# A change to a kernel

A Trainium2 kernel in raw Bass. Each change is traced through the code before it is run; then its result is given, and at the end why.

## The inputs

The reference program's inputs, by name, type and shape:

~~~text
x: float32 [8, 112, 256]
ctx_768: float32 [8, 375, 192]
g_xattn: float32 [1]
g_ffn: float32 [1]
L0_xattn_Wq: float32 [256, 256]
L0_xattn_bq: float32 [256]
L0_xattn_Wk: float32 [192, 256]
L0_xattn_bk: float32 [256]
L0_xattn_Wv: float32 [192, 256]
L0_xattn_bv: float32 [256]
L0_xattn_Wo: float32 [256, 256]
L0_xattn_bo: float32 [256]
L0_ffn_wg: float32 [256, 8]
L0_ffn_W: float32 [8, 256, 256]
L0_ffn_b: float32 [8, 256]
~~~

## The kernel

This version passes the check below. Parts that the changes do not touch are left out, as marked.

~~~python
from contextlib import ExitStack
import concourse.bass as bass
from concourse import mybir
F32 = mybir.dt.float32
BF16 = mybir.dt.bfloat16
I32 = mybir.dt.int32
ALU = mybir.AluOpType
ACT = mybir.ActivationFunctionType
AX = mybir.AxisListType
B, NQ, D = 8, 112, 256
NK, DC = 375, 192
H, HD = 16, 16
E, CAP = 8, 112
SLOTS = E * CAP
EPS = 1e-5
SCALE = HD ** -0.5
KC = DC // 2
CHUNKS = [(0, 128), (128, 128), (256, NK - 256)]
NCH = len(CHUNKS)
G = H // 4
UNITS = G * NCH
QC = NK
KQ = NK + NQ
K_PART = (0, 0, 0, 1, 1, 2)
Q_PART = (0, 1, 2, 0, 1, 0)
PROD = HD * len(K_PART)
FAR = 4096
RING = 3
AT_K1, AT_Q1, AT_SPLIT1 = (1, 2), (3, 4), 5
FIRST_HEADS = 1
AT_V2, AT_V2E = (6, 7), 9
AT_MAXT = 10
AT_ROUTE = 3
EARLY = 3
LAST = B - 1
ROW = 2 * D + 2
X1, GATE, TOKEN = D, 2 * D, 2 * D + 1
def heads_of(unit):
    at = 2 * (unit - FIRST_HEADS)
    return range(max(at, 0), min(at + 2, H))
def build(nc, x, ctxT, gx, gf, wq, bq, wk, wv, wo, bo, wg, wT, be, out):
    slots = nc.dram_tensor("slots", (SLOTS, ROW), F32).ap()
    out_rows = out.rearrange("b n d -> (b n) d")
    with ExitStack() as stack:
        def sb(name, shape, dt=F32):
            return stack.enter_context(nc.sbuf_tensor(name, shape, dt))
        def sem(name):
            return stack.enter_context(nc.semaphore(name))
# ... lines 49 to 52 left out
        wo_sb = sb("wo_sb", [128, 2, D])
        bo_sb = sb("bo_sb", [NQ, D])
        tbo = sb("tbo", [NQ, D])
        wg_sb = sb("wg_sb", [128, 2, E])
        wT_sb = sb("wT_sb", [128, E, 2, D])
        be_sb = sb("be_sb", [NQ, E, D])
        gate_sb = sb("gate_sb", [NQ, 2])
        tanh_sb = sb("tanh_sb", [NQ, 2])
        ident = sb("ident", [128, 128])
        ones_row = sb("ones_row", [1, NQ])
        k_pad = sb("k_pad", [128, NK], BF16)
        half = sb("half", [NQ, B])
        before = sb("before", [NQ, NQ], BF16)
        every = sb("every", [NQ, NQ], BF16)
        expert_no = sb("expert_no", [NQ, B, E])
        x_sb = sb("x_sb", [NQ, B, D])
        rows = sb("rows", [NQ, B, ROW])
# ... lines 70 to 79 left out
        q6 = sb("q6", [128, RING, H, NQ], BF16)
        v_sb = sb("v_sb", [128, RING, NCH, H, 32])
        nmax = sb("nmax", [NQ, H])
        mparts = sb("mparts", [H, 3, NQ], BF16)
        mrest = sb("mrest", [H, NQ])
        prob = sb("prob", [128, 2, 4 * NQ])
        pvT = sb("pvT", [128, NQ * G])
        rden = sb("rden", [128, NQ * G // 32])
        onT = sb("onT", [128, NQ * 2])
        onorm = sb("onorm", [128, 2, NQ])
        st2 = sb("st2", [NQ, B, 6])
        mv2 = sb("mv2", [NQ, B, 2])
        ve2 = sb("ve2", [NQ, B])
        rs2 = sb("rs2", [NQ, B])
        x2T = sb("x2T", [128, B, 2, NQ])
# ... lines 95 to 98 left out
        maskb = sb("maskb", [NQ, B, E], BF16)
        shifted = sb("shifted", [NQ, B, E])
        expd = sb("expd", [NQ, B, E])
# ... lines 102 to 110 left out
        sc = [stack.enter_context(nc.psum_tensor(f"sc{i}", [128, 512], F32)) for i in range(2)]
        stp = [stack.enter_context(nc.psum_tensor(f"stp{i}", [128, 512], F32)) for i in range(2)]
        pj = [stack.enter_context(nc.psum_tensor(f"pj{i}", [128, 512], F32)) for i in range(2)]
        pv = stack.enter_context(nc.psum_tensor("pv", [128, 512], F32))
        misc = stack.enter_context(nc.psum_tensor("misc", [128, 512], F32))
# ... lines 116 to 126 left out
        s_ident = sem("identity_ready")
# ... lines 128 to 133 left out
        s_rstd = sem("rstd_ready")
# ... lines 135 to 147 left out
        s_ve = sem("v_ready")
        s_sc = sem("scores_in_psum")
        s_max = sem("max_taken")
        s_mT = sem("maxT_in_psum")
        s_mh = sem("max_hi_ready")
        s_mp = sem("max_parts_ready")
        s_mrow = sem("max_rows_laid")
        s_st = sem("scoresT_in_psum")
        s_p = sem("probs_ready")
        s_pv = sem("pv_in_psum")
        s_on = sem("normalised")
        s_op = sem("wo_product_in_psum")
        s_x1 = sem("x1_ready")
        s_outx = sem("x1_in_out")
        s_xn2 = sem("xn2_ready")
        s_wg = sem("wg_loaded")
        s_wT = sem("experts_loaded")
        s_x2T = sem("x2T_in_psum")
        s_x2Te = sem("x2T_ready")
# ... lines 167 to 170 left out
        s_shift = sem("shifted_ready")
        s_exp = sem("router_exp_ready")
        s_place = sem("places_in_psum")
        s_slot = sem("slots_ready")
# ... lines 175 to 182 left out
        s_be = sem("expert_biases_loaded")
        s_res = sem("result_ready")
        s_out = sem("out_stored")
        s_chain = sem("vector_chain")
        s_pchain = sem("gpsimd_chain")
        class Seen:
            def __init__(self):
                self.n = {}
# ... lines 191 to 199 left out
        def turns(eng, seen, step):
            for t in range(2):
                step(t, t)
            settle(eng, seen)
            with eng.Fori(0, (B - 2) // RING) as i:
                for k in range(RING):
                    step(2 + k, 2 + k + RING * i)
                settle(eng, seen)
            for t in range(B, B + 2):
                step(t, t)
        def front(t):
            return t < B
        def maxima(t):
            return 1 <= t <= B
        def attention(t):
            return t >= 2
        block = stack.enter_context(nc.Block())
        @block.sync
        def _(sp):
# ... lines 219 to 228 left out
            def lay_rows(b, part):
                laid = s_k60 if b == 0 else s_k6
                sp.wait_ge(s_parts, seen(s_parts))
                for j in range(len(K_PART)):
                    at = slice(HD * j, HD * (j + 1))
                    if K_PART[j] == part:
                        sp.dma_start(k6[at, b % RING, :, :],
                                     parts[:, b % RING, part, :, 0:NK]).then_inc(laid, 16)
                    if Q_PART[j] == part:
                        sp.dma_start(q6[at, b % RING, :, :],
                                     parts[:, b % RING, part, :, QC:KQ]).then_inc(laid, 16)
            def step(t, tb):
                if 2 <= t < B:
                    sp.dma_start(ctx_sb[0:KC, t % RING, :, :],
                                 ctx_b[:, bass.ds(tb, 1), :, :]).then_inc(s_ctx, 16)
                if maxima(t):
                    lay_rows(t - 1, 1)
                    lay_rows(t - 1, 2)
                if front(t):
                    lay_rows(t, 0)
                if t == B:
                    sp.wait_ge(s_empty, seen(s_empty))
                    sp.dma_start(slots.rearrange("(e c) d -> c e d", e=E), xin[:, :, :])\
                      .then_inc(s_cleared, 16)
            turns(sp, seen, step)
            out_v = out.rearrange("b n d -> n b d")
            for lo, hi in ((0, LAST), (LAST, B)):
                sp.wait_ge(s_x1, seen(s_x1))
                sp.dma_start(out_v[:, lo:hi, :], rows[:, lo:hi, X1:X1 + D]).then_inc(s_outx, 16)
            sp.wait_ge(s_scat, seen(s_scat, 16 * B))
            for e in range(E):
                sp.dma_start(xin[:, e, :], slots[e * CAP:(e + 1) * CAP, :]).then_inc(s_xin[e], 16)
        @block.tensor
        def _(pe):
            seen = Seen()
            pe.wait_ge(s_ident, seen(s_ident, 3))
            def turn_xn(lo, hi, bank):
                for b in range(lo, hi):
                    pe.wait_ge(s_xn, seen(s_xn))
                    for c in range(2):
                        at = (2 * (b - lo) + c) * NQ
                        mm = pe.transpose(bank[:, at:at + NQ], xn[:, b, c * 128:(c + 1) * 128],
                                          ident[0:NQ, 0:NQ])
                mm.then_inc(s_xnT, 1)
# ... lines 273 to 294 left out
            def project_kq(t, tb, m):
                for c in range(2):
                    project_k(t, m, c)
                for c in range(2):
                    project_q(t, tb, m, c)
# ... lines 300 to 307 left out
            def scores(b3, h):
                pe.wait_ge(s_max, seen(s_max))
                pe.matmul(sc[h % 2][0:NQ, 0:NK], q6[0:PROD, b3, h, :], k6[0:PROD, b3, h, :],
                          start=True, stop=True).then_inc(s_sc, 1)
            def scores_T(b3, n):
                g, c = divmod(n, NCH)
                k0, kn = CHUNKS[c]
                for j in range(4):
                    h = 4 * g + j
                    mm = pe.matmul(stp[n % 2][0:kn, j * NQ:(j + 1) * NQ],
                                   k6[:, b3, h, k0:k0 + kn], q6[:, b3, h, :], start=True, stop=True)
                mm.then_inc(s_st, 1)
            def probs_v(b3, n):
                g, c = divmod(n, NCH)
                kn = CHUNKS[c][1]
                pe.wait_ge(s_p, seen(s_p))
                for j in range(4):
                    mm = pe.matmul(pv[32 * j:32 * j + 32, g * NQ:(g + 1) * NQ],
                                   v_sb[0:kn, b3, c, 4 * g + j, :],
                                   prob[0:kn, n % 2, j * NQ:(j + 1) * NQ],
                                   start=(c == 0), stop=(c == NCH - 1), tile_position=(0, 32 * j))
                if n == UNITS - 1:
                    mm.then_inc(s_pv, 1)
            def turn_xn2(b):
                pe.wait_ge(s_xn2, seen(s_xn2))
                for c in range(2):
                    mm = pe.transpose(sc[b % 2][:, c * NQ:(c + 1) * NQ],
                                      rows[:, b, c * 128:(c + 1) * 128], ident[0:NQ, 0:NQ])
                mm.then_inc(s_x2T, 1)
            def logits(b):
                pe.wait_ge(s_x2Te, seen(s_x2Te))
                for c in range(2):
                    mm = pe.matmul(pj[0][0:NQ, b * E:(b + 1) * E], x2T[:, b, c, :], wg_sb[:, c, :],
                                   start=(c == 0), stop=(c == 1))
                if b >= LAST - 1:
                    mm.then_inc(s_lg, 1)
            def places(lo, hi):
                pe.wait_ge(s_mask, seen(s_mask))
                for b in range(hi - 1):
                    at = max(lo, b + 1)
                    pe.matmul(pj[1][0:NQ, (at - lo) * E:(hi - lo) * E], every[:, :],
                              maskb[:, b:b + 1, :].to_broadcast([NQ, hi - at, E]),
                              start=(b == 0), stop=False, skip_group_check=True)
                pe.matmul(pj[1][0:NQ, 0:(hi - lo) * E], before[:, :], maskb[:, lo:hi, :],
                          start=False, stop=True, skip_group_check=True).then_inc(s_place, 1)
            def lead_in(t, tb):
                project_kq(t, tb, 1)
                if t == 0:
                    pe.wait_ge(s_wv, seen(s_wv, 16))
                for n in (2, 0, 1):
                    for c in range(2):
                        project_v(t, n, c)
                if t == 0:
                    turn_xn(1, 3, sc[0])
                    pe.wait_ge(s_ident, seen(s_ident))
                else:
                    turn_xn(3, 5, sc[1])
                    turn_xn(5, 7, misc)
                    turn_xn(7, 8, sc[0])
                    pe.wait_ge(s_xnTe, seen(s_xnTe, 3))
            def step(t, tb):
                if t == B:
                    pe.wait_ge(s_ve, seen(s_ve, 2))
                if t == B + 1:
                    pe.wait_ge(s_wg, seen(s_wg, 16))
                    pe.wait_ge(s_tri, seen(s_tri, 2))
                for n in range(UNITS):
                    if front(t) and n == 0:
                        project_kq(t, tb, 0)
                    if t < 2 and n == 0:
                        lead_in(t, tb)
                    if attention(t):
                        if n == 0:
                            pe.wait_ge(s_mrow, seen(s_mrow, 48))
                        scores_T((t - 2) % RING, n)
                    if maxima(t):
                        if n == FIRST_HEADS:
                            laid = s_k60 if t == 1 else s_k6
                            pe.wait_ge(laid, seen(laid, 16 * 2 * len(K_PART)))
                        for h in heads_of(n)[0:1]:
                            scores((t - 1) % RING, h)
                    if 2 <= t < B:
                        if n in AT_K1:
                            project_k(t, 1, AT_K1.index(n))
                        if n in AT_Q1:
                            project_q(t, tb, 1, AT_Q1.index(n))
                        if n in AT_V2:
                            project_v(t, 2, AT_V2.index(n))
                    if maxima(t):
                        for h in heads_of(n)[1:2]:
                            scores((t - 1) % RING, h)
                    if maxima(t) and n == AT_MAXT:
                        pe.wait_ge(s_max, seen(s_max, 0) + 2)
                        pe.transpose(misc[0:H, 0:NQ], nmax[:, :], ident[0:NQ, 0:NQ])\
                          .then_inc(s_mT, 1)
                    if attention(t) and n > 0:
                        probs_v((t - 2) % RING, n - 1)
                    if t == B + 1 and AT_ROUTE <= n < AT_ROUTE + LAST:
                        turn_xn2(n - AT_ROUTE)
                    if t == B + 1 and AT_ROUTE < n <= AT_ROUTE + LAST:
                        logits(n - AT_ROUTE - 1)
                if attention(t):
                    probs_v((t - 2) % RING, UNITS - 1)
                if 2 <= t < B:
                    for n in range(2):
                        for c in range(2):
                            project_v(t, n, c)
                if t == 1:
                    pe.wait_ge(s_wo, seen(s_wo, 16))
                    pe.wait_ge(s_pad, seen(s_pad, 17))
                    pe.wait_ge(s_vones, seen(s_vones))
                if t == B + 1:
                    places(0, LAST)
                if attention(t):
                    pe.wait_ge(s_on, seen(s_on))
                    for g in range(2):
                        mm = pe.matmul(misc[0:NQ, 0:D], onorm[:, g, :], wo_sb[:, g, :],
                                       start=(g == 0), stop=(g == 1))
                    mm.then_inc(s_op, 1)
            pe.wait_ge(s_wk, seen(s_wk, 16))
            turns(pe, seen, step)
            turn_xn2(LAST)
            logits(LAST)
            places(LAST, B)
            banks = (pj[0], pj[1], stp[0], stp[1])
            def product(e):
                pe.wait_ge(s_xinTe, seen(s_xinTe))
                if e >= len(banks):
                    pe.wait_ge(s_yb, e - len(banks) + 1)
                for c in range(2):
                    mm = pe.matmul(banks[e % len(banks)][0:CAP, 0:D], xinT[:, e, c, :],
                                   wT_sb[:, e, c, :], start=(c == 0), stop=(c == 1))
                mm.then_inc(s_y, 1)
# ... lines 441 to 451 left out
        def _(act):
# ... lines 453 to 464 left out
            def leave(dst, src, signal):
                nc.scalar.activation(dst, src, ACT.Copy).then_inc(signal, 1)
            def leave_hi(t, m):
                act.wait_ge(s_kq, seen(s_kq))
                leave(parts[:, t % RING, 0, m, :], pj[m][:, 0:KQ], s_hi)
# ... lines 470 to 479 left out
            def leave_v01(t):
                act.wait_ge(s_v, seen(s_v))
                leave(v_sb[:, t % RING, 0:2, :, 0:HD],
                      (stp if t < 2 else pj)[0][:, :].rearrange("p (c h d) -> p c h d", c=2, h=H), s_ve)
            XN_TURNS = (((1, 3, sc[0]),), ((3, 5, sc[1]), (5, 7, misc), (7, 8, sc[0])))
            def step(t, tb):
                for n in range(UNITS):
                    if t == 0 and n == 0:
                        act.wait_ge(s_xnT, seen(s_xnT))
                        leave(xnT[:, 0, :, :].rearrange("p c n -> p (c n)"), misc[:, 0:2 * NQ], s_xnTe)
                    if front(t) and n == 0:
                        leave_hi(t, 0)
                    if attention(t):
                        act.wait_ge(s_st, seen(s_st))
                        kn = CHUNKS[n % NCH][1]
                        nc.scalar.activation(prob[0:kn, n % 2, :], stp[n % 2][0:kn, 0:4 * NQ],
                                             ACT.Exp, scale=SCALE).then_inc(s_p, 1)
                    if front(t) and n == 0:
                        copy_mid(t, 0)
                    if 2 <= t < B:
                        if n == AT_Q1[1]:
                            leave_hi(t, 1)
                        if n == AT_SPLIT1:
                            copy_mid(t, 1)
                        if n == AT_V2E:
                            leave_v2(t)
                    if t < 2 and n == 0:
                        leave_hi(t, 1)
                        copy_mid(t, 1)
                        leave_v2(t)
                        leave_v01(t)
                        for lo, hi, bank in XN_TURNS[t]:
                            act.wait_ge(s_xnT, seen(s_xnT))
                            leave(xnT[:, lo:hi, :, :].rearrange("p b c n -> p (b c n)"),
                                  bank[:, 0:2 * (hi - lo) * NQ], s_xnTe)
                    if maxima(t) and n == AT_MAXT:
                        act.wait_ge(s_mT, seen(s_mT))
                        leave(mparts[:, 0, :], misc[0:H, 0:NQ], s_mh)
                    if t == B + 1 and AT_ROUTE <= n < AT_ROUTE + LAST:
                        b = n - AT_ROUTE
                        act.wait_ge(s_x2T, seen(s_x2T))
                        leave(x2T[:, b, :, :].rearrange("p c n -> p (c n)"), sc[b % 2][:, 0:2 * NQ],
                              s_x2Te)
                if maxima(t):
                    act.wait_ge(s_mp, seen(s_mp))
                    for j in range(3):
                        act.dma_start(q6[PROD + j:PROD + j + 1, (t - 1) % RING, :, :],
                                      mparts[:, j, :]).then_inc(s_mrow, 16)
                if 2 <= t < B:
                    leave_v01(t)
                if t == B:
                    act.dma_start(wg_sb[:, :, :], wg.rearrange("c p e -> p c e")).then_inc(s_wg, 16)
                    act.dma_start(wT_sb[:, :, :, :], wT.rearrange("e c p f -> p e c f"))\
                       .then_inc(s_wT, 16)
                    act.dma_start(be_sb[:, :, :], be.partition_broadcast(NQ)).then_inc(s_be, 16)
            def router_exp(lo, hi):
                act.wait_ge(s_shift, seen(s_shift))
                nc.scalar.activation(expd[:, lo:hi, :], shifted[:, lo:hi, :], ACT.Exp)\
                    .then_inc(s_exp, 1)
            turns(act, seen, step)
            router_exp(0, LAST)
            act.wait_ge(s_x2T, seen(s_x2T))
            leave(x2T[:, LAST, :, :].rearrange("p c n -> p (c n)"), sc[LAST % 2][:, 0:2 * NQ], s_x2Te)
            router_exp(LAST, B)
            for e in range(E):
                act.wait_ge(s_xinT, seen(s_xinT))
                leave(xinT[:, e, :, :].rearrange("p c n -> p (c n)"), sc[e % 2][:, 0:2 * CAP], s_xinTe)
        @block.vector
        def _(dve):
            seen = Seen()
            def link(ins):
                ins.then_inc(s_chain, 1)
                dve.wait_ge(s_chain, seen(s_chain))
            def statistics(lo, hi):
                for b in range(lo, hi):
                    link(nc.vector.bn_stats(st1[:, b, :], x_sb[:, b, :]))
                for b in range(lo, hi):
                    ins = nc.vector.bn_aggr(mv1[:, b, :], st1[:, b, :])
                ins.then_inc(s_stat, 1)
            def normalise(lo, hi):
                dve.wait_ge(s_rstd, seen(s_rstd))
                for b in range(lo, hi):
                    nc.vector.tensor_scalar(xn[:, b, :], x_sb[:, b, :], mv1[:, b, 0:1], rs1[:, b:b + 1],
                                            ALU.subtract, ALU.mult).then_inc(s_xn, 1)
            def route(lo, hi):
                lg = pj[0][0:NQ, lo * E:hi * E].rearrange("p (b e) -> p b e", e=E)
                each = [NQ, hi - lo, E]
                dve.wait_ge(s_lg, seen(s_lg))
                link(nc.vector.tensor_reduce(lmax[:, lo:hi], lg, axis=AX.X, op=ALU.max))
                top = lmax[:, lo:hi].unsqueeze(2).to_broadcast(each)
                nc.vector.tensor_tensor(shifted[:, lo:hi, :], lg, top, ALU.subtract)\
                    .then_inc(s_shift, 1)
                link(nc.vector.tensor_tensor(hit[:, lo:hi, :], lg, top, ALU.is_equal))
                link(nc.vector.scalar_tensor_tensor(cand[:, lo:hi, :], hit[:, lo:hi, :], -float(E),
                                                    expert_no[:, lo:hi, :], ALU.mult, ALU.add))
                link(nc.vector.tensor_reduce(idx[:, lo:hi], cand[:, lo:hi, :], axis=AX.X, op=ALU.min))
                nc.vector.tensor_tensor(maskb[:, lo:hi, :], cand[:, lo:hi, :],
                                        idx[:, lo:hi].unsqueeze(2).to_broadcast(each), ALU.is_equal)\
                    .then_inc(s_mask, 1)
            def assign(lo, hi):
                dve.wait_ge(s_place, seen(s_place))
                before_me = pj[1][0:NQ, 0:(hi - lo) * E].rearrange("p (b e) -> p b e", e=E)
                link(nc.vector.tensor_tensor(own[:, lo:hi, :], before_me, maskb[:, lo:hi, :], ALU.mult))
                link(nc.vector.tensor_reduce(place[:, lo:hi], own[:, lo:hi, :], axis=AX.X, op=ALU.add))
                link(nc.vector.tensor_scalar(kept[:, lo:hi], place[:, lo:hi], float(CAP), None,
                                             ALU.is_lt))
                link(nc.vector.scalar_tensor_tensor(slotf[:, lo:hi], idx[:, lo:hi], float(CAP),
                                                    place[:, lo:hi], ALU.mult, ALU.add))
                link(nc.vector.scalar_tensor_tensor(slot2[:, lo:hi], kept[:, lo:hi], -float(FAR),
                                                    slotf[:, lo:hi], ALU.mult, ALU.add))
                dve.wait_ge(s_exp, seen(s_exp))
                link(nc.vector.tensor_reduce(esum[:, lo:hi], expd[:, lo:hi, :], axis=AX.X, op=ALU.add))
                link(nc.vector.reciprocal(esum[:, lo:hi], esum[:, lo:hi]))
                nc.vector.tensor_scalar(rows[:, lo:hi, GATE], esum[:, lo:hi], tanh_sb[:, 1:2], None,
                                        ALU.mult)
                nc.vector.tensor_scalar(slot[:, lo:hi], slot2[:, lo:hi], float(FAR + E * CAP), None,
                                        ALU.add).then_inc(s_slot, 1)
            def statistics_2(lo, hi):
                for b in range(lo, hi):
                    ins = nc.vector.bn_aggr(mv2[:, b, :], st2[:, b, :])
                ins.then_inc(s_stat, 1)
            def normalise_2(lo, hi):
                dve.wait_ge(s_rstd, seen(s_rstd))
                for b in range(lo, hi):
                    nc.vector.tensor_scalar(rows[:, b, 0:D], rows[:, b, X1:X1 + D], mv2[:, b, 0:1],
                                            rs2[:, b:b + 1], ALU.subtract, ALU.mult).then_inc(s_xn2, 1)
            nc.vector.memset(ctx_sb[KC:128, 0, :, :], 1.0).then_inc(s_ident, 1)
            nc.vector.memset(ones_row[:, :], 1.0).then_inc(s_ident, 1)
            dve.sem_inc(s_max, 2)
            dve.wait_ge(s_x, seen(s_x, 16))
            statistics(0, 1)
            normalise(0, 1)
            def split(t, m):
                dve.wait_ge(s_hi, seen(s_hi))
                if t > 0 and m == 0:
                    dve.wait_ge(s_lo, seen(s_lo))
                nc.vector.tensor_tensor(rest[:, m, :], pj[m][:, 0:KQ],
                                        parts[:, t % RING, 0, m, :], ALU.subtract)\
                    .then_inc(s_rest, 1)
            def step(t, tb):
                if t == B + 1:
                    dve.drain().then_inc(s_x1, 1)
                    statistics_2(0, LAST)
                    normalise_2(0, LAST)
                for n in range(UNITS):
                    if maxima(t):
                        for h in heads_of(n):
                            dve.wait_ge(s_sc, seen(s_sc))
                            nc.vector.tensor_reduce(nmax[:, h:h + 1], sc[h % 2][0:NQ, 0:NK], axis=AX.X,
                                                    op=ALU.max, negate=True).then_inc(s_max, 1)
# ... lines 630 to 636 left out
                    if t == 0 and n == 0:
                        dve.drain().then_inc(s_first, 1)
                        normalise(1, 3)
                        statistics(3, B)
                        normalise(3, B)
                    if maxima(t) and n == AT_MAXT:
                        dve.wait_ge(s_mh, seen(s_mh))
                        link(nc.vector.tensor_tensor(mrest[:, :], misc[0:H, 0:NQ], mparts[:, 0, :],
                                                     ALU.subtract))
                        link(nc.vector.tensor_copy(mparts[:, 1, :], mrest[:, :]))
                        nc.vector.tensor_tensor(mparts[:, 2, :], mrest[:, :], mparts[:, 1, :],
                                                ALU.subtract).then_inc(s_mp, 1)
                if t == 0:
                    dve.wait_ge(s_tanh, seen(s_tanh))
# ... lines 651 to 653 left out
                if t == 1:
                    dve.wait_ge(s_xbo, seen(s_xbo))
                    dve.wait_ge(s_eno, seen(s_eno))
                if t == B + 1:
                    route(0, LAST)
                if attention(t):
                    dve.wait_ge(s_pv, seen(s_pv))
                    blocks = NQ * G // 32
                    turned = pvT[:, :].rearrange("p (k i) -> p k i", i=32)
# ... lines 663 to 668 left out
                                  .to_broadcast([128, 2, blocks // 2, HD]), ALU.mult))
                    nc.vector.transpose(onorm[:, :, :].rearrange("p g n -> p (g n)"), onT[:, :])\
                        .then_inc(s_on, 1)
                if t == B + 1:
                    assign(0, LAST)
                if attention(t):
                    dve.wait_ge(s_op, seen(s_op))
                    tok = bass.ds(tb - 2, 1)
                    link(nc.vector.scalar_tensor_tensor(rows[:, tok, X1:X1 + D], misc[0:NQ, 0:D],
                                                        tanh_sb[:, 0:1], x_sb[:, tok, :],
                                                        ALU.mult, ALU.add))
                    link(nc.vector.bn_stats(st2[:, tok, :], rows[:, tok, X1:X1 + D]))
            turns(dve, seen, step)
            statistics_2(LAST, B)
            dve.drain().then_inc(s_x1, 1)
            normalise_2(LAST, B)
            route(LAST, B)
            assign(LAST, B)
            dve.wait_ge(s_be, seen(s_be, 16))
            banks = (pj[0], pj[1], stp[0], stp[1])
            for e in range(E):
                dve.wait_ge(s_y, seen(s_y))
                nc.vector.tensor_tensor(yb[:, e, :], banks[e % 4][0:CAP, 0:D], be_sb[:, e, :], ALU.add)\
                    .then_inc(s_yb, 1)
# ... lines 693 to 697 left out
        def _(pool):
            seen = Seen()
            def link(ins):
                ins.then_inc(s_pchain, 1)
                pool.wait_ge(s_pchain, seen(s_pchain))
            def rstd(ve, mv, rs, lo, hi):
                pool.wait_ge(s_stat, seen(s_stat))
                link(nc.gpsimd.tensor_scalar(ve[:, lo:hi], mv[:, lo:hi, 1], EPS, None, ALU.add))
                nc.gpsimd.tensor_tensor(rs[:, lo:hi], ve[:, lo:hi], half[:, lo:hi], ALU.pow)\
                    .then_inc(s_rstd, 1)
            def scatter(lo, hi):
                for b in range(lo, hi):
                    nc.gpsimd.indirect_dma_start(
                        slots, bass.IndirectOffsetOnAxis(ap=slot[:, b:b + 1], axis=0), rows[:, b, :],
                        None, bounds_check=SLOTS - 1, oob_is_err=False).then_inc(s_scat, 16)
            link(nc.gpsimd.memset(ident[:, :], 0.0))
            nc.gpsimd.affine_select(out=ident[:, :], in_=ident[:, :], compare_op=ALU.not_equal,
                                    fill=1.0, base=0, pattern=[[-1, 128]],
                                    channel_multiplier=1).then_inc(s_ident, 1)
            link(nc.gpsimd.memset(half[:, :], -0.5))
            link(nc.gpsimd.memset(k_pad[PROD:128, :], 0.0))
            link(nc.gpsimd.memset(k_pad[PROD:PROD + 3, :], 1.0))
            pool.sem_inc(s_kpad, 1)
            rstd(ve1, mv1, rs1, 0, 1)
# ... lines 722 to 725 left out
            def constants():
                nc.gpsimd.memset(v_sb[:, :, :, :, HD:32], 1.0).then_inc(s_vones, 1)
                link(nc.gpsimd.memset(xin[:, :, :], 0.0))
                nc.gpsimd.iota(xin[:, :, TOKEN].bitcast(I32), pattern=[[0, E]], base=FAR,
                               channel_multiplier=0).then_inc(s_empty, 1)
                nc.gpsimd.iota(rows[:, :, TOKEN].bitcast(I32), pattern=[[NQ, B]], base=0,
                               channel_multiplier=1)
                nc.gpsimd.memset(every[:, :], 1.0).then_inc(s_tri, 1)
                link(nc.gpsimd.memset(before[:, :], 1.0))
                nc.gpsimd.affine_select(out=before[:, :], in_=before[:, :], compare_op=ALU.is_gt,
                                        fill=0.0, base=0, pattern=[[1, NQ]],
                                        channel_multiplier=-1).then_inc(s_tri, 1)
                nc.gpsimd.iota(expert_no[:, :, :], pattern=[[0, B], [1, E]], base=0,
                               channel_multiplier=0, allow_small_or_imprecise_dtypes=True)\
                    .then_inc(s_eno, 1)
            def step(t, tb):
                if front(t):
                    for m in range(2):
                        pool.wait_ge(s_mid, seen(s_mid))
                        if m == 1:
                            pool.sem_inc(s_parts, 1)
                        ins = nc.gpsimd.tensor_tensor(parts[:, t % RING, 2, m, :], rest[:, m, :],
                                                      parts[:, t % RING, 1, m, :], ALU.subtract)
                        if m == 0:
                            link(ins)
                            pool.sem_inc(s_lo, 1)
                        if t == 0 and m == 0:
                            rstd(ve1, mv1, rs1, 1, 3)
                    ins.then_inc(s_parts, 1)
                if t == 0:
                    rstd(ve1, mv1, rs1, 3, B)
                    pool.wait_ge(s_tbo, seen(s_tbo))
                    nc.gpsimd.tensor_tensor(x_sb[:, :, :], x_sb[:, :, :],
                                            tbo[:, :].unsqueeze(1).to_broadcast([NQ, B, D]),
                                            ALU.add).then_inc(s_xbo, 1)
                    constants()
                if t == B + 1:
                    rstd(ve2, mv2, rs2, 0, LAST)
            turns(pool, seen, step)
            pool.wait_ge(s_slot, seen(s_slot))
            pool.wait_ge(s_cleared, seen(s_cleared, 16))
            scatter(0, EARLY)
            rstd(ve2, mv2, rs2, LAST, B)
            scatter(EARLY, LAST)
            pool.wait_ge(s_slot, seen(s_slot))
            scatter(LAST, B)
            pool.wait_ge(s_outx, seen(s_outx, 32))
            for e in range(E):
                pool.wait_ge(s_res, seen(s_res))
                nc.gpsimd.indirect_dma_start(
                    out_rows, bass.IndirectOffsetOnAxis(
# ... lines 777 to 779 left out
def kernel(x, ctx_768, g_xattn, g_ffn, L0_xattn_Wq, L0_xattn_bq, L0_xattn_Wk, L0_xattn_bk,
# ... lines 781 to 809 left out
    args = [nc.dram_tensor(n, a.shape, mybir.dt.from_np(a.dtype), kind="ExternalInput").ap()
            for n, a in arrays.items()]
    args.append(nc.dram_tensor("out", (B, NQ, D), F32, kind="ExternalOutput").ap())
# ... lines 813 to 815 left out
~~~

## The check

Each version is built for the chip and then run in the instruction-level simulator with its race detector on. The run must end, and the outputs must be finite and agree with the reference within bounds. A version can fail by a data race, a semaphore race, a deadlock, NaN or inf, wrong values, a read of memory that it has not written, or a refusal by the build. The simulator fills memory that was never written with NaN and refuses most reads of bytes that still belong to an earlier tile.

## Change 1, to the kernel above

~~~diff
--- before.py
+++ after.py
@@ -30,9 +30,9 @@
 FIRST_HEADS = 1
 AT_V2, AT_V2E = (6, 7), 9
 AT_MAXT = 10
-AT_ROUTE = 3
-EARLY = 3
-LAST = B - 1
+ROUTED = ((0, B - 2), (B - 2, B - 1), (B - 1, B))
+AT_NORM2, AT_TURN2 = 2, 3
+AT_X1, AT_ASSIGN, AT_NORM6, AT_TURN6, AT_ROUTE6, AT_PLACES6 = 1, 2, 3, 5, 7, 8
 ROW = 2 * D + 2
 X1, GATE, TOKEN = D, 2 * D, 2 * D + 1
 def heads_of(unit):
@@ -59,6 +59,7 @@
         gate_sb = sb("gate_sb", [NQ, 2])
         tanh_sb = sb("tanh_sb", [NQ, 2])
         ident = sb("ident", [128, 128])
+        ident_b = sb("ident_b", [NQ, NQ], BF16)
         ones_row = sb("ones_row", [1, NQ])
         k_pad = sb("k_pad", [128, NK], BF16)
         half = sb("half", [NQ, B])
@@ -80,8 +81,9 @@
         q6 = sb("q6", [128, RING, H, NQ], BF16)
         v_sb = sb("v_sb", [128, RING, NCH, H, 32])
         nmax = sb("nmax", [NQ, H])
-        mparts = sb("mparts", [H, 3, NQ], BF16)
-        mrest = sb("mrest", [H, NQ])
+        mrest = sb("mrest", [NQ, H])
+        mparts = sb("mparts", [NQ, 3, H], BF16)
+        mrows = sb("mrows", [3 * H, NQ], BF16)
         prob = sb("prob", [128, 2, 4 * NQ])
         pvT = sb("pvT", [128, NQ * G])
         rden = sb("rden", [128, NQ * G // 32])
@@ -148,9 +150,10 @@
         s_ve = sem("v_ready")
         s_sc = sem("scores_in_psum")
         s_max = sem("max_taken")
-        s_mT = sem("maxT_in_psum")
-        s_mh = sem("max_hi_ready")
         s_mp = sem("max_parts_ready")
+        s_mT = sem("max_parts_in_psum")
+        s_mrows = sem("max_rows_ready")
+        s_identv = sem("identity_for_dve")
         s_mrow = sem("max_rows_laid")
         s_st = sem("scoresT_in_psum")
         s_p = sem("probs_ready")
@@ -246,13 +249,13 @@
                     lay_rows(t - 1, 2)
                 if front(t):
                     lay_rows(t, 0)
-                if t == B:
+                if t == 1:
                     sp.wait_ge(s_empty, seen(s_empty))
                     sp.dma_start(slots.rearrange("(e c) d -> c e d", e=E), xin[:, :, :])\
                       .then_inc(s_cleared, 16)
             turns(sp, seen, step)
             out_v = out.rearrange("b n d -> n b d")
-            for lo, hi in ((0, LAST), (LAST, B)):
+            for lo, hi in ROUTED:
                 sp.wait_ge(s_x1, seen(s_x1))
                 sp.dma_start(out_v[:, lo:hi, :], rows[:, lo:hi, X1:X1 + D]).then_inc(s_outx, 16)
             sp.wait_ge(s_scat, seen(s_scat, 16 * B))
@@ -261,7 +264,7 @@
         @block.tensor
         def _(pe):
             seen = Seen()
-            pe.wait_ge(s_ident, seen(s_ident, 3))
+            pe.wait_ge(s_ident, seen(s_ident, 4))
             def turn_xn(lo, hi, bank):
                 for b in range(lo, hi):
                     pe.wait_ge(s_xn, seen(s_xn))
@@ -331,7 +334,7 @@
             def turn_xn2(b):
                 pe.wait_ge(s_xn2, seen(s_xn2))
                 for c in range(2):
-                    mm = pe.transpose(sc[b % 2][:, c * NQ:(c + 1) * NQ],
+                    mm = pe.transpose(pj[1][:, c * NQ:(c + 1) * NQ],
                                       rows[:, b, c * 128:(c + 1) * 128], ident[0:NQ, 0:NQ])
                 mm.then_inc(s_x2T, 1)
             def logits(b):
@@ -339,16 +342,16 @@
                 for c in range(2):
                     mm = pe.matmul(pj[0][0:NQ, b * E:(b + 1) * E], x2T[:, b, c, :], wg_sb[:, c, :],
                                    start=(c == 0), stop=(c == 1))
-                if b >= LAST - 1:
+                if b + 1 in (ROUTED[0][1], ROUTED[1][1], ROUTED[2][1]):
                     mm.then_inc(s_lg, 1)
             def places(lo, hi):
                 pe.wait_ge(s_mask, seen(s_mask))
                 for b in range(hi - 1):
                     at = max(lo, b + 1)
-                    pe.matmul(pj[1][0:NQ, (at - lo) * E:(hi - lo) * E], every[:, :],
+                    pe.matmul(sc[1][0:NQ, (at - lo) * E:(hi - lo) * E], every[:, :],
                               maskb[:, b:b + 1, :].to_broadcast([NQ, hi - at, E]),
                               start=(b == 0), stop=False, skip_group_check=True)
-                pe.matmul(pj[1][0:NQ, 0:(hi - lo) * E], before[:, :], maskb[:, lo:hi, :],
+                pe.matmul(sc[1][0:NQ, 0:(hi - lo) * E], before[:, :], maskb[:, lo:hi, :],
                           start=False, stop=True, skip_group_check=True).then_inc(s_place, 1)
             def lead_in(t, tb):
                 project_kq(t, tb, 1)
@@ -365,10 +368,15 @@
                     turn_xn(5, 7, misc)
                     turn_xn(7, 8, sc[0])
                     pe.wait_ge(s_xnTe, seen(s_xnTe, 3))
+            def through_wo():
+                pe.wait_ge(s_on, seen(s_on))
+                for g in range(2):
+                    mm = pe.matmul(misc[0:NQ, 0:D], onorm[:, g, :], wo_sb[:, g, :],
+                                   start=(g == 0), stop=(g == 1))
+                mm.then_inc(s_op, 1)
             def step(t, tb):
                 if t == B:
                     pe.wait_ge(s_ve, seen(s_ve, 2))
-                if t == B + 1:
                     pe.wait_ge(s_wg, seen(s_wg, 16))
                     pe.wait_ge(s_tri, seen(s_tri, 2))
                 for n in range(UNITS):
@@ -378,7 +386,7 @@
                         lead_in(t, tb)
                     if attention(t):
                         if n == 0:
-                            pe.wait_ge(s_mrow, seen(s_mrow, 48))
+                            pe.wait_ge(s_mrow, seen(s_mrow, 16))
                         scores_T((t - 2) % RING, n)
                     if maxima(t):
                         if n == FIRST_HEADS:
@@ -397,15 +405,27 @@
                         for h in heads_of(n)[1:2]:
                             scores((t - 1) % RING, h)
                     if maxima(t) and n == AT_MAXT:
-                        pe.wait_ge(s_max, seen(s_max, 0) + 2)
-                        pe.transpose(misc[0:H, 0:NQ], nmax[:, :], ident[0:NQ, 0:NQ])\
-                          .then_inc(s_mT, 1)
+                        pe.wait_ge(s_mp, seen(s_mp))
+                        pe.matmul(sc[0][0:3 * H, 0:NQ], mparts[:, :, :].rearrange("p j h -> p (j h)"),
+                                  ident_b[:, :], start=True, stop=True).then_inc(s_mT, 1)
+                    if t == B + 1 and n == AT_X1:
+                        through_wo()
                     if attention(t) and n > 0:
                         probs_v((t - 2) % RING, n - 1)
-                    if t == B + 1 and AT_ROUTE <= n < AT_ROUTE + LAST:
-                        turn_xn2(n - AT_ROUTE)
-                    if t == B + 1 and AT_ROUTE < n <= AT_ROUTE + LAST:
-                        logits(n - AT_ROUTE - 1)
+                    if t == B:
+                        if AT_TURN2 < n <= AT_TURN2 + B - 2:
+                            logits(n - AT_TURN2 - 1)
+                        if AT_TURN2 <= n < AT_TURN2 + B - 2:
+                            turn_xn2(n - AT_TURN2)
+                    if t == B + 1:
+                        if n == AT_ASSIGN:
+                            places(*ROUTED[0])
+                        if n == AT_TURN6:
+                            turn_xn2(B - 2)
+                        if n == AT_TURN6 + 1:
+                            logits(B - 2)
+                        if n == AT_PLACES6:
+                            places(*ROUTED[1])
                 if attention(t):
                     probs_v((t - 2) % RING, UNITS - 1)
                 if 2 <= t < B:
@@ -416,19 +436,13 @@
                     pe.wait_ge(s_wo, seen(s_wo, 16))
                     pe.wait_ge(s_pad, seen(s_pad, 17))
                     pe.wait_ge(s_vones, seen(s_vones))
-                if t == B + 1:
-                    places(0, LAST)
-                if attention(t):
-                    pe.wait_ge(s_on, seen(s_on))
-                    for g in range(2):
-                        mm = pe.matmul(misc[0:NQ, 0:D], onorm[:, g, :], wo_sb[:, g, :],
-                                       start=(g == 0), stop=(g == 1))
-                    mm.then_inc(s_op, 1)
+                if attention(t) and t != B:
+                    through_wo()
             pe.wait_ge(s_wk, seen(s_wk, 16))
             turns(pe, seen, step)
-            turn_xn2(LAST)
-            logits(LAST)
-            places(LAST, B)
+            turn_xn2(B - 1)
+            logits(B - 1)
+            places(*ROUTED[2])
             banks = (pj[0], pj[1], stp[0], stp[1])
             def product(e):
                 pe.wait_ge(s_xinTe, seen(s_xinTe))
@@ -481,6 +495,13 @@
                 act.wait_ge(s_v, seen(s_v))
                 leave(v_sb[:, t % RING, 0:2, :, 0:HD],
                       (stp if t < 2 else pj)[0][:, :].rearrange("p (c h d) -> p c h d", c=2, h=H), s_ve)
+            def leave_x2T(b):
+                act.wait_ge(s_x2T, seen(s_x2T))
+                leave(x2T[:, b, :, :].rearrange("p c n -> p (c n)"), pj[1][:, 0:2 * NQ], s_x2Te)
+            def router_exp(lo, hi):
+                act.wait_ge(s_shift, seen(s_shift))
+                nc.scalar.activation(expd[:, lo:hi, :], shifted[:, lo:hi, :], ACT.Exp)\
+                    .then_inc(s_exp, 1)
             XN_TURNS = (((1, 3, sc[0]),), ((3, 5, sc[1]), (5, 7, misc), (7, 8, sc[0])))
             def step(t, tb):
                 for n in range(UNITS):
@@ -512,35 +533,31 @@
                             act.wait_ge(s_xnT, seen(s_xnT))
                             leave(xnT[:, lo:hi, :, :].rearrange("p b c n -> p (b c n)"),
                                   bank[:, 0:2 * (hi - lo) * NQ], s_xnTe)
+                    if t == 1 and n == 0:
+                        act.dma_start(wg_sb[:, :, :], wg.rearrange("c p e -> p c e")).then_inc(s_wg, 16)
+                        act.dma_start(wT_sb[:, :, :, :], wT.rearrange("e c p f -> p e c f"))\
+                           .then_inc(s_wT, 16)
+                        act.dma_start(be_sb[:, :, :], be.partition_broadcast(NQ)).then_inc(s_be, 16)
                     if maxima(t) and n == AT_MAXT:
                         act.wait_ge(s_mT, seen(s_mT))
-                        leave(mparts[:, 0, :], misc[0:H, 0:NQ], s_mh)
-                    if t == B + 1 and AT_ROUTE <= n < AT_ROUTE + LAST:
-                        b = n - AT_ROUTE
-                        act.wait_ge(s_x2T, seen(s_x2T))
-                        leave(x2T[:, b, :, :].rearrange("p c n -> p (c n)"), sc[b % 2][:, 0:2 * NQ],
-                              s_x2Te)
+                        leave(mrows[:, :], sc[0][0:3 * H, 0:NQ], s_mrows)
+                    if t == B and AT_TURN2 <= n < AT_TURN2 + B - 2:
+                        leave_x2T(n - AT_TURN2)
+                    if t == B + 1 and n == AT_ASSIGN - 1:
+                        router_exp(*ROUTED[0])
+                    if t == B + 1 and n == AT_TURN6:
+                        leave_x2T(B - 2)
+                    if t == B + 1 and n == AT_ROUTE6:
+                        router_exp(*ROUTED[1])
                 if maxima(t):
-                    act.wait_ge(s_mp, seen(s_mp))
-                    for j in range(3):
-                        act.dma_start(q6[PROD + j:PROD + j + 1, (t - 1) % RING, :, :],
-                                      mparts[:, j, :]).then_inc(s_mrow, 16)
+                    act.wait_ge(s_mrows, seen(s_mrows))
+                    act.dma_start(q6[PROD:PROD + 3, (t - 1) % RING, :, :],
+                                  mrows[:, :]).then_inc(s_mrow, 16)
                 if 2 <= t < B:
                     leave_v01(t)
-                if t == B:
-                    act.dma_start(wg_sb[:, :, :], wg.rearrange("c p e -> p c e")).then_inc(s_wg, 16)
-                    act.dma_start(wT_sb[:, :, :, :], wT.rearrange("e c p f -> p e c f"))\
-                       .then_inc(s_wT, 16)
-                    act.dma_start(be_sb[:, :, :], be.partition_broadcast(NQ)).then_inc(s_be, 16)
-            def router_exp(lo, hi):
-                act.wait_ge(s_shift, seen(s_shift))
-                nc.scalar.activation(expd[:, lo:hi, :], shifted[:, lo:hi, :], ACT.Exp)\
-                    .then_inc(s_exp, 1)
             turns(act, seen, step)
-            router_exp(0, LAST)
-            act.wait_ge(s_x2T, seen(s_x2T))
-            leave(x2T[:, LAST, :, :].rearrange("p c n -> p (c n)"), sc[LAST % 2][:, 0:2 * NQ], s_x2Te)
-            router_exp(LAST, B)
+            leave_x2T(B - 1)
+            router_exp(*ROUTED[2])
             for e in range(E):
                 act.wait_ge(s_xinT, seen(s_xinT))
                 leave(xinT[:, e, :, :].rearrange("p c n -> p (c n)"), sc[e % 2][:, 0:2 * CAP], s_xinTe)
@@ -578,7 +595,7 @@
                     .then_inc(s_mask, 1)
             def assign(lo, hi):
                 dve.wait_ge(s_place, seen(s_place))
-                before_me = pj[1][0:NQ, 0:(hi - lo) * E].rearrange("p (b e) -> p b e", e=E)
+                before_me = sc[1][0:NQ, 0:(hi - lo) * E].rearrange("p (b e) -> p b e", e=E)
                 link(nc.vector.tensor_tensor(own[:, lo:hi, :], before_me, maskb[:, lo:hi, :], ALU.mult))
                 link(nc.vector.tensor_reduce(place[:, lo:hi], own[:, lo:hi, :], axis=AX.X, op=ALU.add))
                 link(nc.vector.tensor_scalar(kept[:, lo:hi], place[:, lo:hi], float(CAP), None,
@@ -598,14 +615,23 @@
                 for b in range(lo, hi):
                     ins = nc.vector.bn_aggr(mv2[:, b, :], st2[:, b, :])
                 ins.then_inc(s_stat, 1)
-            def normalise_2(lo, hi):
-                dve.wait_ge(s_rstd, seen(s_rstd))
-                for b in range(lo, hi):
-                    nc.vector.tensor_scalar(rows[:, b, 0:D], rows[:, b, X1:X1 + D], mv2[:, b, 0:1],
-                                            rs2[:, b:b + 1], ALU.subtract, ALU.mult).then_inc(s_xn2, 1)
+            def normalise_2(b):
+                if b in (ROUTED[0][0], ROUTED[1][0], ROUTED[2][0]):
+                    dve.wait_ge(s_rstd, seen(s_rstd))
+                nc.vector.tensor_scalar(rows[:, b, 0:D], rows[:, b, X1:X1 + D], mv2[:, b, 0:1],
+                                        rs2[:, b:b + 1], ALU.subtract, ALU.mult).then_inc(s_xn2, 1)
+            def add_x(b):
+                dve.wait_ge(s_op, seen(s_op))
+                tok = bass.ds(b, 1)
+                link(nc.vector.scalar_tensor_tensor(rows[:, tok, X1:X1 + D], misc[0:NQ, 0:D],
+                                                    tanh_sb[:, 0:1], x_sb[:, tok, :],
+                                                    ALU.mult, ALU.add))
+                link(nc.vector.bn_stats(st2[:, tok, :], rows[:, tok, X1:X1 + D]))
             nc.vector.memset(ctx_sb[KC:128, 0, :, :], 1.0).then_inc(s_ident, 1)
             nc.vector.memset(ones_row[:, :], 1.0).then_inc(s_ident, 1)
             dve.sem_inc(s_max, 2)
+            dve.wait_ge(s_identv, seen(s_identv))
+            nc.vector.tensor_copy(ident_b[:, :], ident[0:NQ, 0:NQ]).then_inc(s_ident, 1)
             dve.wait_ge(s_x, seen(s_x, 16))
             statistics(0, 1)
             normalise(0, 1)
@@ -617,10 +643,9 @@
                                         parts[:, t % RING, 0, m, :], ALU.subtract)\
                     .then_inc(s_rest, 1)
             def step(t, tb):
-                if t == B + 1:
+                if t == B:
                     dve.drain().then_inc(s_x1, 1)
-                    statistics_2(0, LAST)
-                    normalise_2(0, LAST)
+                    statistics_2(*ROUTED[0])
                 for n in range(UNITS):
                     if maxima(t):
                         for h in heads_of(n):
@@ -639,9 +664,24 @@
                         normalise(1, 3)
                         statistics(3, B)
                         normalise(3, B)
+                    if t == B and AT_NORM2 <= n < AT_NORM2 + B - 2:
+                        normalise_2(n - AT_NORM2)
+                    if t == B + 1 and n == AT_X1:
+                        add_x(B - 2)
+                        dve.drain().then_inc(s_x1, 1)
+                        statistics_2(*ROUTED[1])
+                    if t == B + 1 and n == AT_ASSIGN:
+                        assign(*ROUTED[0])
+                    if t == B + 1 and n == AT_NORM6:
+                        normalise_2(B - 2)
+                    if t == B + 1 and n == AT_ROUTE6:
+                        route(*ROUTED[1])
+                    if t == B + 1 and n == AT_PLACES6:
+                        assign(*ROUTED[1])
                     if maxima(t) and n == AT_MAXT:
-                        dve.wait_ge(s_mh, seen(s_mh))
-                        link(nc.vector.tensor_tensor(mrest[:, :], misc[0:H, 0:NQ], mparts[:, 0, :],
+                        dve.drain()
+                        link(nc.vector.tensor_copy(mparts[:, 0, :], nmax[:, :]))
+                        link(nc.vector.tensor_tensor(mrest[:, :], nmax[:, :], mparts[:, 0, :],
                                                      ALU.subtract))
                         link(nc.vector.tensor_copy(mparts[:, 1, :], mrest[:, :]))
                         nc.vector.tensor_tensor(mparts[:, 2, :], mrest[:, :], mparts[:, 1, :],
@@ -654,8 +694,6 @@
                 if t == 1:
                     dve.wait_ge(s_xbo, seen(s_xbo))
                     dve.wait_ge(s_eno, seen(s_eno))
-                if t == B + 1:
-                    route(0, LAST)
                 if attention(t):
                     dve.wait_ge(s_pv, seen(s_pv))
                     blocks = NQ * G // 32
@@ -669,21 +707,16 @@
                                   .to_broadcast([128, 2, blocks // 2, HD]), ALU.mult))
                     nc.vector.transpose(onorm[:, :, :].rearrange("p g n -> p (g n)"), onT[:, :])\
                         .then_inc(s_on, 1)
-                if t == B + 1:
-                    assign(0, LAST)
-                if attention(t):
-                    dve.wait_ge(s_op, seen(s_op))
-                    tok = bass.ds(tb - 2, 1)
-                    link(nc.vector.scalar_tensor_tensor(rows[:, tok, X1:X1 + D], misc[0:NQ, 0:D],
-                                                        tanh_sb[:, 0:1], x_sb[:, tok, :],
-                                                        ALU.mult, ALU.add))
-                    link(nc.vector.bn_stats(st2[:, tok, :], rows[:, tok, X1:X1 + D]))
+                if t == B:
+                    route(*ROUTED[0])
+                elif attention(t):
+                    add_x(tb - 2)
             turns(dve, seen, step)
-            statistics_2(LAST, B)
+            statistics_2(*ROUTED[2])
             dve.drain().then_inc(s_x1, 1)
-            normalise_2(LAST, B)
-            route(LAST, B)
-            assign(LAST, B)
+            normalise_2(B - 1)
+            route(*ROUTED[2])
+            assign(*ROUTED[2])
             dve.wait_ge(s_be, seen(s_be, 16))
             banks = (pj[0], pj[1], stp[0], stp[1])
             for e in range(E):
@@ -715,6 +748,7 @@
                                     fill=1.0, base=0, pattern=[[-1, 128]],
                                     channel_multiplier=1).then_inc(s_ident, 1)
             link(nc.gpsimd.memset(half[:, :], -0.5))
+            pool.sem_inc(s_identv, 1)
             link(nc.gpsimd.memset(k_pad[PROD:128, :], 0.0))
             link(nc.gpsimd.memset(k_pad[PROD:PROD + 3, :], 1.0))
             pool.sem_inc(s_kpad, 1)
@@ -754,22 +788,23 @@
                     ins.then_inc(s_parts, 1)
                 if t == 0:
                     rstd(ve1, mv1, rs1, 3, B)
+                    constants()
                     pool.wait_ge(s_tbo, seen(s_tbo))
                     nc.gpsimd.tensor_tensor(x_sb[:, :, :], x_sb[:, :, :],
                                             tbo[:, :].unsqueeze(1).to_broadcast([NQ, B, D]),
                                             ALU.add).then_inc(s_xbo, 1)
-                    constants()
+                if t == B:
+                    rstd(ve2, mv2, rs2, *ROUTED[0])
                 if t == B + 1:
-                    rstd(ve2, mv2, rs2, 0, LAST)
+                    rstd(ve2, mv2, rs2, *ROUTED[1])
             turns(pool, seen, step)
-            pool.wait_ge(s_slot, seen(s_slot))
             pool.wait_ge(s_cleared, seen(s_cleared, 16))
-            scatter(0, EARLY)
-            rstd(ve2, mv2, rs2, LAST, B)
-            scatter(EARLY, LAST)
-            pool.wait_ge(s_slot, seen(s_slot))
-            scatter(LAST, B)
-            pool.wait_ge(s_outx, seen(s_outx, 32))
+            for n, (lo, hi) in enumerate(ROUTED):
+                if n == 2:
+                    rstd(ve2, mv2, rs2, lo, hi)
+                pool.wait_ge(s_slot, seen(s_slot))
+                scatter(lo, hi)
+            pool.wait_ge(s_outx, seen(s_outx, 48))
             for e in range(E):
                 pool.wait_ge(s_res, seen(s_res))
                 nc.gpsimd.indirect_dma_start(
~~~

### Trace

1. Hunks in order.
- Constants: `ROUTED` = (0,6),(6,7),(7,8); new unit numbers; `AT_ROUTE`, `EARLY`, `LAST` removed.
- Buffers: `ident_b` new; `mrest` [112,16]; `mparts` [112,3,16]; `mrows` [48,112].
- Semaphores: `s_mh` out; `s_mrows`, `s_identv` in; `s_mT` reused.
- SP: slots cleared at t=1; three x1 stores.
- PE: initial `s_ident` 4; `turn_xn2` to `pj[1]`; places to `sc[1]`; `through_wo` for token 6 moved to t=9 n=1; max turn is a bf16 matmul into `sc[0]`; `s_mrow` 16; tokens 0-5 routed in t=8, token 6 in t=9.
- ACT: weight loads at t=1, one max DMA, moved copies and exps.
- DVE: `ident_b` copy, maxima split before the turn, interleaved routing.
- Pool: `s_identv`, `constants()` earlier, three rstd/scatter groups, `s_outx` 48.

2. Space: `ident_b` and `mrows` add 224 bytes each; `mparts` falls from 672 to 96, `mrest` from 448 to 64. The net is a decrease. No space question.

3. Is `ident` written before DVE copies it? Pool issues `affine_select(...).then_inc(s_ident, 1)`, then `link(memset(half))`, then `pool.sem_inc(s_identv, 1)`. The link waits for memset completion. The Trainium skill's GPSIMD reference says each core starts the next instruction only after its own share of the previous one, and completion needs all eight cores. So a finished `half` memset implies finished `ident`. Pool waits on nothing from DVE before this.

4. `s_ident`: PE waits for 4: affine, two memsets, `ident_b`. A later `seen(s_ident)` in `lead_in` wants a fifth, formerly the fourth, from an unprinted line. It cannot be checked whether that increment could replace one of the four; the printed shift by one is consistent.

5. Max path numerically. DVE: `mparts[:,0,:]` = bf16(nmax), the rest likewise in three parts, each read-after-write linked. PE: lhsT [112,48], rhs `ident_b` [112,112], out `sc[0][0:48,0:112]`, row j*16+h. bf16 times one is exact in fp32, and the bf16 copy to `mrows` is exact. The DMA puts 48x112 into `q6[96:99]` = 3x16x112, the same 5376 elements in j,h,n order. Differing shapes: `lay_rows` already moves [128,2,375] into [16,16,375], so an operand pair of unequal shape with partition regrouping is passed as written. Neither side steps partitions in a later dim. One DMA gives 16, matching `seen(s_mrow, 16)`.

6. Does `nmax` reach the first copy complete? The last reductions (heads 14,15) are issued at n=8; at n=10 a bare `dve.drain()` precedes `tensor_copy(mparts[:, 0, :], nmax[:, :])`. The Trainium skill's PSUM page says drain waits for the engine to go fully idle. The DVE copy follows it on the same queue, so all 16 columns are written. The remaining doubt is only whether the detector credits a drain without an increment.

7. `sc[0]` reuse. Before the matmul, PE waits `s_mp`, later than every maxima read. Afterwards ACT reads it and raises `s_mrows`; ACT waits that, then issues the DMA; PE waits `s_mrow` at n=0 of the next turn, before `scores` head 0 at n=1. For t=1 that wait is at t=2; for t=8 at t=9. `mparts` and `mrows` overwrites follow the same chain: DVE at n=10 has received `s_sc` from scores behind that wait, and ACT waits `s_mT` behind it.

8. Misc bank: the max product left it. `through_wo` at t waits `s_on`, which follows `s_pv`; `probs_v(10)` waited an exp ACT issued after `leave_v2` at n=9. Whichever bank `leave_v2` uses, its read is over. At t=9 n=1 `through_wo` rewrites misc; `add_x(6)` reads it after `s_op`; the final `through_wo` waits an `s_on` issued by DVE after that read.

9. `pv` at t=9: can `probs_v(0)` overwrite values DVE still reads from t=8? At n=1 `through_wo()` stands before the `attention(t) and n > 0` line and waits `s_on`, raised after the t=8 reads. Closed.

10. One bank `pj[1]` for turns in t=8. n=3: turn(0). n=4: `logits(0)` waits `s_x2Te`, then turn(1). n=8: logits(4), turn(5). n=9: logits(5), `s_lg`=1. Each turn follows ACT's copy of the previous. First use: PE waited `s_ve` 2 at t=8 start, and split reads precede DVE's `normalise_2`, whose `s_xn2` PE awaits. `pj[0]` is likewise free before logits(0). Token 6 writes `pj[0]` at t=9 n=6, after `add_x(6)`, hence after route(0,6) read it on DVE.

11. Liveness at t=8: DVE drains, aggregates, Pool gives rstd at t=8, DVE normalises 0..5 at n=2..7; PE turns at n=3..8; ACT copies at n=3..8 after its exp n. PE `probs_v(n-1)` needs only ACT unit n-1. At n=10 DVE gives `s_mp` with no return wait. Tail: route(0,6) needs logits(5) at PE n=9.

12. Liveness at t=9: ACT n=1 exp uses `s_shift` from t=8. PE n=1 wo, DVE n=1 add, Pool rstd. PE n=2 places(0,6) after `s_mask`; DVE assign. DVE n=3 normalise 6; PE and ACT n=5 turn; PE n=6 logits; DVE n=7 route; ACT n=7 exp after its own `s_p`; PE n=8 `probs_v(7)`, places(6,7); DVE n=8 assign. No edge points backward.

13. Places in `sc[1]`: (0,6): b=0 starts on columns 8..48, clearing the bank's bits, so `before` overwrites columns 0..8 and adds elsewhere. (6,7): six `every` products on columns 0..8, then `before`. Rewriting at n=8 waits a mask issued by DVE after assign(0,6), which linked its read of `sc[1]`. Maxima reads ended in t=8.

14. Counts. `s_lg`: b=5,6,7, three routes. `s_rstd`: waits at b=0,6,7 for three rstd. `s_stat`, `s_slot`, `s_x1`: three each; `s_outx` 3*16=48. Every token is covered: `add_x(tb-2)` for t=2..7 gives 0..5, then 6, and t=9 gives 7. The first drain at t=8 therefore covers exactly 0..5. Scatter groups sum to 8 DMAs, `s_scat` 128.

15. Clearing at t=1: Pool's `constants()` at t=0 raises `s_empty` after the linked memset and iota; it waits for nothing from SP's t=1. `xin` is reloaded only after all scatters, which follow `s_cleared`. Moving `constants()` before the `s_tbo` wait leaves that wait in front of the `x_sb` write. `v_sb` ones use columns 16..32, disjoint from ACT's 0..16. The weight loads fill buffers of their own, read after `s_wg` and `s_be`; the `s_wT` wait is unprinted.

16. `settle` and `Seen` are left out; each of these semaphores has a single waiting engine (`s_mp` and `s_mrow` PE, `s_mT` and `s_mrows` ACT, `s_identv` DVE), as with the semaphores already waited in the loop. Unprinted uses of removed names cannot be judged.

17. No fault stands. The riskiest new access is the `nmax` read behind the bare `dve.drain()`, closed by that drain; next is `sc[0]` reuse, closed by `pe.wait_ge(s_mrow, seen(s_mrow, 16))`. The forecast is that the version passes.

Verdict before the run: it passes the check (chance of passing: 82 in 100).

### Result

The version passed the check.

## Why change 1 passed

A near version failed with a data race:

~~~text
PsumBankConflict: PSUM bank conflict (core 0): PE WRITE(pv) and the earlier DVE READ(pv) both use PSUM bank 6, partitions 0-31, and nothing orders them: the earlier instruction is DVE instruction #253 and engine PE is only synchronized with DVE instructions through #252.
Prior Instruction I-1964 : DVE StreamTranspose wait:S[pv_in_psum]>=1 out=[dt.float32@pvT_set:[[448, 128], [1, 448]]] in=[dt.float32@pv_set:[[512, 128], [1, 448]]]  update:S[vector_chain]++1
[cut]
~~~

From that version to this one:

~~~diff
--- before.py
+++ after.py
@@ -409,4 +409,6 @@
                         pe.matmul(sc[0][0:3 * H, 0:NQ], mparts[:, :, :].rearrange("p j h -> p (j h)"),
                                   ident_b[:, :], start=True, stop=True).then_inc(s_mT, 1)
+                    if t == B + 1 and n == AT_X1:
+                        through_wo()
                     if attention(t) and n > 0:
                         probs_v((t - 2) % RING, n - 1)
@@ -417,6 +419,4 @@
                             turn_xn2(n - AT_TURN2)
                     if t == B + 1:
-                        if n == AT_X1:
-                            through_wo()
                         if n == AT_ASSIGN:
                             places(*ROUTED[0])
~~~

The easiest place to break is `pv` at the start of t=9. The change takes `through_wo()` out of the end of t=8 (`if attention(t) and t != B:`). With it goes the wait `pe.wait_ge(s_on, seen(s_on))`, which had kept the next turn's `probs_v` behind DVE's reads of `pv`. `s_p` comes from ACT and says nothing about those reads.

In this version the t=9, n=1 branch runs `through_wo()` before `probs_v((t - 2) % RING, n - 1)`. Its `s_on` is raised by the transpose into `onorm`, issued after DVE's linked read of `pv`, so the first new write to `pv` comes later.

The near version had the same call after `probs_v`. Its message names PE WRITE(pv) against DVE instruction #253, the StreamTranspose from `pv_set` to `pvT_set`, on bank 6, partitions 0-31, with PE synchronized only through #252. The writer is likely `probs_v` of unit 0 at t=9. Only the place of the call differs.

The message gives the ordering rule. The Trainium skill's PSUM page adds that two engines in one bank and quadrant at once raise `PSUM_COLLISION`. The original kernel was protected by `wait_ge(s_on, ...)` at the end of every attention turn.

On a chip. No chip run of this version is shown, and a pass in the simulator leaves that open.

The trace in hindsight. The forecast was right. Step 9 decided it: it asked about `pv` and closed it with the `s_on` wait inside `through_wo()`, placed before `probs_v`. Step 17 ranked the `nmax` read and `sc[0]` above it, though the near run broke at `pv`.

The result settles step 6's doubt for the simulator: the bare `dve.drain()` is accepted ahead of the `nmax` read. It also settles there the unseen fifth `s_ident` increment of step 4. Step 15's `s_wT` wait and step 16's `settle` and `Seen` rested on left-out lines.

To carry over. When a block holding a wait is moved out of one loop turn, list every buffer that wait protected, and check that its new place still precedes the next write to each, here `pv`.
